# A change to a kernel

A Trainium2 kernel in raw Bass. Each change is traced through the code before it is run; then its result is given, and at the end why.

## The inputs

From the reference program:

~~~python
kernel_name = 'mk_seq_postln_d1_jaxref_r4_2c2746'
_drawn_inputs = setup_inputs
def setup_inputs(seed: int=0):
    np.random.seed(seed)
    _w = jnp.asarray
    def _L0_attn_setup():
        import jax, jax.numpy as jnp
        import numpy as np
        D_MODEL = 256
        NUM_HEADS = 16
        HEAD_DIM = D_MODEL // NUM_HEADS
        key = jax.random.key(seed)
        ks = jax.random.split(key, 5)
        B, S = (4, 512)
        x = jax.random.normal(ks[0], (B, S, D_MODEL), dtype=jnp.float32)
        scale = 1.0 / np.sqrt(D_MODEL)
        qkv_w = jax.random.normal(ks[1], (3 * D_MODEL, D_MODEL), dtype=jnp.float32) * scale
        qkv_b = jnp.zeros((3 * D_MODEL,), dtype=jnp.float32)
        out_w = jax.random.normal(ks[2], (D_MODEL, D_MODEL), dtype=jnp.float32) * scale
        out_b = jnp.zeros((D_MODEL,), dtype=jnp.float32)
        return {'x': x, 'qkv_w': qkv_w, 'qkv_b': qkv_b, 'out_w': out_w, 'out_b': out_b}
    _L0_attn_in = _L0_attn_setup()
    def _L0_ffn_setup():
        import jax, jax.numpy as jnp
        import numpy as np
        B, S, H = (2, 1024, 256)
        E, K, I = (8, 2, 352)
        key = jax.random.key(seed)
        ks = jax.random.split(key, 9)
        sc = 0.02
        return {'hidden_states': jax.random.normal(ks[0], (B, S, H), jnp.float32), 'gate_w': jax.random.normal(ks[1], (E, H), jnp.float32) * sc, 'w_gate': jax.random.normal(ks[2], (E, H, I), jnp.float32) * sc, 'w_up': jax.random.normal(ks[3], (E, H, I), jnp.float32) * sc, 'w_down': jax.random.normal(ks[4], (E, I, H), jnp.float32) * sc, 'sw_gate': jax.random.normal(ks[5], (H, I), jnp.float32) * sc, 'sw_up': jax.random.normal(ks[6], (H, I), jnp.float32) * sc, 'sw_down': jax.random.normal(ks[7], (I, H), jnp.float32) * sc, 'shared_gate_w': jax.random.normal(ks[8], (1, H), jnp.float32) * sc}
    _L0_ffn_in = _L0_ffn_setup()
    _d = {'L0_attn_x': _L0_attn_in['x'], 'L0_attn_qkv_w': _L0_attn_in['qkv_w'], 'L0_attn_qkv_b': _L0_attn_in['qkv_b'], 'L0_attn_out_w': _L0_attn_in['out_w'], 'L0_attn_out_b': _L0_attn_in['out_b'], 'L0_ffn_gate_w': _L0_ffn_in['gate_w'], 'L0_ffn_w_gate': _L0_ffn_in['w_gate'], 'L0_ffn_w_up': _L0_ffn_in['w_up'], 'L0_ffn_w_down': _L0_ffn_in['w_down'], 'L0_ffn_sw_gate': _L0_ffn_in['sw_gate'], 'L0_ffn_sw_up': _L0_ffn_in['sw_up'], 'L0_ffn_sw_down': _L0_ffn_in['sw_down'], 'L0_ffn_shared_gate_w': _L0_ffn_in['shared_gate_w']}
    _x0 = _d['L0_attn_x']
    _d['L0_attn_x'] = jax.random.normal(jax.random.fold_in(jax.random.key(seed), 1), (8, 1024, 256), dtype=_x0.dtype)
    del _x0
    return _d
def setup_inputs(seed=0):
    import zlib
    import numpy as np
    out = dict(_drawn_inputs(seed))
    spreads = {'L0_attn_qkv_b': (0.0, 0.1), 'L0_attn_out_b': (0.0, 0.1)}
    factors = {'L0_ffn_gate_w': 4.616,
     'L0_ffn_w_gate': 4.053,
     'L0_ffn_w_up': 4.014,
     'L0_ffn_w_down': 4.003,
     'L0_ffn_sw_gate': 5.509,
     'L0_ffn_sw_up': 5.466,
     'L0_ffn_sw_down': 5.456,
     'L0_ffn_shared_gate_w': 8.0}
    for name, (base, spread) in spreads.items():
        noise = np.random.default_rng([zlib.crc32(name.encode()), seed]).standard_normal(out[name].shape)
        drawn = base * np.exp(spread * noise) if base else spread * noise
        out[name] = jnp.asarray(drawn.astype(out[name].dtype))
    for name, factor in factors.items():
        out[name] = (out[name] * factor).astype(out[name].dtype)
    return out
~~~

## The kernel

This version passes the check below. Parts that the changes do not touch are left out, as marked.

~~~python
from contextlib import ExitStack
import concourse.bass as bass
from concourse import mybir
F32 = mybir.dt.float32
BF16 = mybir.dt.bfloat16
ALU = mybir.AluOpType
ACT = mybir.ActivationFunctionType
AX = mybir.AxisListType
P = 128
NH = 16
HD = 16
MM_N = 512
VW = 32
Q_PART = (0, 0, 0, 1, 1, 2)
K_PART = (0, 1, 2, 0, 1, 0)
KS = len(Q_PART) * HD
MROWS = 3
def hold(eng, passed, s, value):
    eng.wait_ge(s, value)
    eng.sem_inc(passed, 1)
def attention(nc, xT, wqkT, wvT, qk_b, v_b, ctx_out, qk_parts, blank, sem):
    B, D, S = xT.shape
    DK = D // P
    NT = S // P
    NHALF = S // MM_N
    NQK = 2 * D // P
    HT = P // HD
    RING = 8
    QC = S // 4
    SCALE = 1.0 / HD ** 0.5
    PAIRS = NH // 2
    NCH = NT + NQK * NHALF
    TILES = (0, 2, 1, 3)
    with ExitStack() as ctx:
        def sb(name, shape, dt=F32):
            return ctx.enter_context(nc.sbuf_tensor(name, shape, dt))
        def pb(name, shape, dt=F32):
            return ctx.enter_context(nc.psum_tensor(name, shape, dt))
        q_aug = sb("q_aug", [P, NH, S], BF16)
        k_aug = sb("k_aug", [P, NH, S], BF16)
        probs = sb("probs", [P, RING, S])
# ... lines 42 to 70 left out
        const = sem("const")
# ... lines 72 to 182 left out
        def _(pool):
            for m in (identf, identb, zeros):
                nc.gpsimd.memset(m[:, :], 0.0).then_inc(const, 1)
            nc.gpsimd.memset(v_st[:, :, :, HD + 1:VW], 0.0).then_inc(const, 1)
            nc.gpsimd.memset(v_st[:, :, :, HD:HD + 1], 1.0).then_inc(const, 1)
            pool.wait_ge(const, 5)
            nc.gpsimd.memset(k_aug[KS:KS + MROWS, :, :], -1.0).then_inc(const, 1)
            pool.wait_ge(const, 6)
            for m in (identf, identb):
                nc.gpsimd.affine_select(out=m[:, :], in_=m[:, :], compare_op=ALU.not_equal, fill=1.0,
                                        base=0, pattern=[[-1, P]], channel_multiplier=1).then_inc(const, 1)
            pool.sem_inc(v_staged, 1)
            def stage_v(b, h, k):
                n = b * NH + h
                pool.wait_ge(pv_done, 8 * n + 1)
                nc.gpsimd.tensor_tensor(v_st[:, k, :, 0:HD], v_sb[:, :, h * HD:(h + 1) * HD],
                                        zeros[:, 0:NT * HD].rearrange("p (t d) -> p t d", d=HD),
                                        ALU.add).then_inc(v_staged, 1)
            def batch(b, prep):
                pool.wait_ge(v_ev, NT * b + NT)
                stage_v(b, 0, 0)
                if prep:
                    for i in range(NQK):
                        stage_v(b, 2 * i + 1, 1)
                        split(nc.gpsimd, pool, b + 1, i, 0)
                        stage_v(b, 2 * i + 2, 0)
                        split(nc.gpsimd, pool, b + 1, i, 1)
                for h in range(9 if prep else 1, NH):
                    stage_v(b, h, h % 2)
            with pool.Fori(0, B - 1) as b:
                batch(b, True)
            batch(B - 1, False)
# ... lines 215 to 454 left out
def feed_forward(nc, x, ctx_in, outT, out_b, gatesT, w_gate, w_up, w_down, x1_rows, shared_rows, rows_in, rows_out, out, sem):
    T, D = x.shape
    NE = w_gate.shape[0] - 1
    FI = w_gate.shape[2]
    TT = T // P
    DK = D // P
    FCH = [(i, min(P, FI - i)) for i in range(0, FI, P)]
    NC = len(FCH)
    TOPK = 2
    ROUTED = rows_in.shape[0] // P
    UNITS = TT + ROUTED
    EPS = 1e-5
    U = 4
    NG = NE + 1
    assert TT % U == 0 and UNITS % U == 0
    def wait(eng, s, value):
        if not (isinstance(value, int) and value <= 0):
            eng.wait_ge(s, value)
    def pipeline(eng, step, behind):
        for t in range(2 * U):
            step(t, t % U, t // U)
        with eng.Fori(2, TT // U) as i:
            for k in range(U):
                step(i * U + k, k, i)
        for t in range(TT, TT + behind):
            step(t, t % U, t // U)
    def live(t):
        return not isinstance(t, int) or 0 <= t < TT
    HALF = TT // 2
    PHASES = ((0, HALF), (HALF, HALF + ROUTED), (HALF + ROUTED, UNITS))
    SEND, EXPERTS, SUM = range(3)
    LAST = HALF + ROUTED
    assert all(a % U == 0 for a, _ in PHASES)
    def units(eng, step, behind, peel=1):
        for ph, (a, b) in enumerate(PHASES):
# ... lines 490 to 496 left out
    def phase(u, ph):
        if not isinstance(u, int):
            return ph
        return next((p for p, (a, b) in enumerate(PHASES) if a <= u < b), None)
    def rows_of(u, ph):
        ph = phase(u, ph)
# ... lines 503 to 507 left out
    def tile_of(a, t):
        return a[bass.ds(t * P, P), :]
    def body(k, i, lag):
        return i + (k - lag) // U
    with ExitStack() as ctx:
        def sb(name, shape, dt=F32):
            return ctx.enter_context(nc.sbuf_tensor("ff_" + name, shape, dt))
        def pb(name, shape, dt=F32):
            return ctx.enter_context(nc.psum_tensor("ff_" + name, shape, dt))
        wg = sb("wg", [P, DK, NE + 1, FI])
        wu = sb("wu", [P, DK, NE + 1, FI])
        wd = sb("wd", [P, NC, NE + 1, D])
        wo = sb("wo", [P, DK, D])
        ob = sb("ob", [P, D])
        gates = sb("gates", [P, DK, NG])
        eps = sb("eps", [P, 1])
        minus_half = sb("minus_half", [P, 1])
        ident = sb("ident", [P, P])
        c_in = sb("c_in", [P, U, D])
        x_in = sb("x_in", [P, U, D])
        cT = sb("cT", [P, 2, DK, P])
        res = sb("res", [P, U, D])
        x1 = sb("x1", [P, U, D])
        x1T = sb("x1T", [P, 2, DK, P])
        stats = sb("stats", [P, U, 6])
        mv = sb("mv", [P, U, 2])
        std = sb("std", [P, U, 1])
        rstd = sb("rstd", [P, U, 1])
        logits = sb("logits", [P, TT, NG])
        wide = [P, TT, NE]
        probs = sb("router_probs", wide)
        rest = sb("router_rest", wide)
        first = sb("router_first", wide)
        second = sb("router_second", wide)
        score = sb("router_score", wide)
        order = sb("router_order", wide)
        chosen = sb("router_chosen", wide, BF16)
        scan = [sb(f"router_scan{i}", wide) for i in range(2)]
        place = sb("router_place", wide)
        tops = sb("router_tops", [P, 5, TT, 1])
        weights = sb("weights", [P, 3, TT, 1])
        pos = sb("pos", [P, TOPK, TT], mybir.dt.uint32)
        posf = sb("posf", [P, TOPK, TT])
        need_i = sb("need_i", [P, 2, NE], mybir.dt.int32)
        need = sb("need", [P, 4, NE])
        unit_no = sb("unit_no", [1, UNITS])
        unit_ex = sb("unit_ex", [1, 2, UNITS])
        unit_tab = sb("unit_tab", [1, UNITS], mybir.dt.int32)
        before = sb("before", [P, P], BF16)
        ones = sb("ones", [P, P], BF16)
        HC = NC * P
        u_in = sb("u_in", [P, U, D])
        uT = sb("uT", [P, 2, DK, P])
        silu = sb("silu", [P, 2, FI])
        hid = sb("hid", [P, 2, HC])
        hT = sb("hT", [P, 2, NC, P])
        u_out = sb("u_out", [P, U, D])
        to = sb("to", [P, U, TOPK, 2, 1], mybir.dt.uint32)
        wsl = sb("wsl", [P, U, 3, 2, 1])
        y_in = sb("y_in", [P, U, 2, TOPK, D])
        x_send = y_in[:, :, 0, :, :]
        s_in = sb("s_in", [P, U, D])
        sums = sb("sums", [P, U, 2, D])
        normed = sb("normed", [P, U, 2, D])
        stats2 = sb("stats2", [P, U, 2, 6])
        mv2 = sb("mv2", [P, U, 2, 2])
        veps = sb("veps", [P, U, 2, 1])
        rstd2 = sb("rstd2", [P, U, 2, 1])
        shift = sb("shift", [P, U, 2, 1])
        ps_t = pb("ps_t", [P, DK, P])
        ps_o = pb("ps_o", [P, D])
        ps_t2 = pb("ps_t2", [P, DK, P])
        ps_l = pb("ps_l", [P, 64])
        ps_g = pb("ps_g", [P, MM_N])
        ps_u = pb("ps_u", [P, MM_N])
        ps_h = pb("ps_h", [P, NC, P])
        ps_y = pb("ps_y", [P, MM_N])
        ct_banks = (ps_t[:, :, :], ps_g[:, 0:D].rearrange("p (d n) -> p d n", n=P))
        pr_banks = (ps_o[:, :], ps_u[:, 0:D])
        xt_banks = (ps_t2[:, :, :], ps_y[:, 0:D].rearrange("p (d n) -> p d n", n=P))
        lo_banks = (ps_l[:, 0:NG], ps_h[:, 0, 0:NG])
        small_in = sem("small_in")
        big_in = sem("big_in")
        const = sem("const")
        c_ld = [sem(f"c_ld{k}") for k in range(U)]
        x_ld = [sem(f"x_ld{k}") for k in range(U)]
# ... lines 594 to 601 left out
        xturn = sem("xturn")
        xt_ev = sem("xt_ev")
        logit = sem("logit")
        l_ev = sem("l_ev")
        rt = sem("rt")
# ... lines 607 to 610 left out
        ut_ev = sem("ut_ev")
        gu = sem("gu")
        silu_done = sem("silu_done")
        h_done = sem("h_done")
        hturn = sem("hturn")
        ht_ev = sem("ht_ev")
        down = sem("down")
        y_ev = sem("y_ev")
        y_st = [sem(f"y_st{k}") for k in range(U)]
        send_ld = [sem(f"send_ld{k}") for k in range(U)]
# ... lines 621 to 626 left out
        f_shift = sem("f_shift")
        f_norm = sem("f_norm")
        passed = sem("passed")
        o_st = [sem(f"o_st{k}") for k in range(U)]
        R_SUB = 2
        R_CHOSEN = R_SUB + 3 + 2 + 5 + 1 + 5 + 2 + TOPK + 1
        R_ALL = (R_CHOSEN + 1 + 2 * (TT.bit_length() - 1) + 2 + 5 + 2 * (NE.bit_length() - 1) + 3
                 + 2 * TOPK + 1 + 1 + NE + 1)
        F_SUMS, F_STEPS = 2 * TOPK, 2 * TOPK + 4
        block = ctx.enter_context(nc.Block())
        @block.sync
        def _(sp):
            sp.dma_start(wo[:, :, :], outT.rearrange("(c p) n -> p c n", p=P)).then_inc(small_in, 16)
            sp.dma_start(ob[:, :], out_b.partition_broadcast(P)).then_inc(small_in, 16)
            sp.dma_start(gates[:, :, :], gatesT.rearrange("(c p) n -> p c n", p=P)).then_inc(small_in, 16)
            def load_ctx(t, k):
                wait(sp, cturn, t - U + 1)
                sp.dma_start(c_in[:, k, :], tile_of(ctx_in, t)).then_inc(c_ld[k], 16)
            def load_x(t, k):
# ... lines 646 to 650 left out
            def first_part(t, k, i):
                if live(t):
                    load_ctx(t, k)
                if live(t - 1):
                    load_x(t - 1, (k - 1) % U)
                if live(t - 7):
                    store(t - 7, (k - 7) % U)
            def load_weights(e, k):
                one = bass.ds(e, 1)
                full = (NC - 1) * P
                if k < 2:
                    w, src = ((wg, w_gate), (wu, w_up))[k]
                    sp.dma_start(w[:, :, one, :].rearrange("p c e n -> p c (e n)"),
                                 src[one, :, :].rearrange("e (c p) n -> p (e c) n", p=P)).then_inc(big_in, 16)
                elif k == 2:
                    sp.dma_start(wd[:, 0:NC - 1, one, :].rearrange("p c e n -> p c (e n)"),
                                 w_down[one, 0:full, :].rearrange("e (c p) n -> p (e c) n", p=P)).then_inc(big_in, 16)
                else:
                    sp.dma_start(wd[0:FI - full, NC - 1, one, :].rearrange("p e n -> p (e n)"),
                                 w_down[one, full:FI, :].rearrange("e p n -> p (e n)")).then_inc(big_in, 16)
            for t in range(2 * U):
                first_part(t, t % U, t // U)
                if t >= U:
                    load_weights(NE, t % U)
            with sp.Fori(2, 2 + NE) as i:
                for k in range(U):
                    first_part(i * U + k, k, i)
                    load_weights(i - 2, k)
            with sp.Fori(2 + NE, TT // U) as i:
                for k in range(U):
                    first_part(i * U + k, k, i)
# ... lines 682 to 693 left out
            def load_shared(q, k):
                wait(sp, f_step, F_STEPS * (q - U) + 1)
                sp.dma_start(s_in[:, k, :], tile_of(shared_rows, q)).then_inc(s_ld[k], 16)
            def store_sums(q, k):
                sp.wait_ge(f_norm, 2 * q + 2)
                for h in range(2):
                    sp.dma_start(tile_of(out, q + h * HALF), normed[:, k, h, :]).then_inc(o_st[k], 16)
            for k in range(U):
                sp.wait_ge(x1_st[k], 16 * (TT // U) + 16)
            def unit(u, k, i, ph):
                if isinstance(u, int) and u == HALF:
                    for j in range(U):
                        sp.wait_ge(sent[j], 2 * TOPK * 16 * (HALF // U))
                if isinstance(u, int) and u == LAST:
                    for j in range(U):
                        sp.wait_ge(y_st[j], 16 * (HALF // U) + 16)
                if phase(u, ph) is not None:
                    load_unit(u, k, ph)
                if phase(u, ph) == SEND:
                    load_send(u, k, i)
                if phase(u - 4, ph) in (SEND, EXPERTS):
                    store_unit(u - 4, k, ph)
                if phase(u - 1, ph) == SUM:
                    load_shared(u - 1 - LAST, (k - 1) % U)
                if phase(u - 8, ph) == SUM:
                    store_sums(u - 8 - LAST, k)
            units(sp, unit, 8, peel=2)
            for k in range(U):
                sp.wait_ge(o_st[k], 2 * 16 * (HALF // U) + 16)
        @block.gpsimd
        def _(pool):
            nc.gpsimd.memset(ident[:, :], 0.0).then_inc(const, 1)
            nc.gpsimd.memset(before[:, :], 1.0).then_inc(const, 1)
            nc.gpsimd.memset(ones[:, :], 1.0).then_inc(const, 1)
            nc.gpsimd.memset(eps[:, :], EPS).then_inc(const, 1)
            nc.gpsimd.memset(minus_half[:, :], -0.5).then_inc(const, 1)
            nc.gpsimd.memset(hid[:, :, FI:HC], 0.0).then_inc(const, 1)
            pool.wait_ge(const, 6)
            nc.gpsimd.affine_select(out=ident[:, :], in_=ident[:, :], compare_op=ALU.not_equal, fill=1.0,
                                    base=0, pattern=[[-1, P]], channel_multiplier=1).then_inc(const, 1)
            nc.gpsimd.affine_select(out=before[:, :], in_=before[:, :], compare_op=ALU.is_gt, fill=0.0,
                                    base=0, pattern=[[1, P]], channel_multiplier=-1).then_inc(const, 1)
            nc.gpsimd.iota(order[:, :, :], pattern=[[0, TT], [-1, NE]], base=NE, channel_multiplier=0,
                           allow_small_or_imprecise_dtypes=True).then_inc(const, 1)
            nc.gpsimd.iota(unit_no[:, :], pattern=[[1, UNITS]], base=-HALF, channel_multiplier=0,
                           allow_small_or_imprecise_dtypes=True).then_inc(const, 1)
            pool.wait_ge(small_in, 48)
            def bias(t, k, i):
                pool.wait_ge(x_ld[k], 16 * (i + 1))
                nc.gpsimd.tensor_tensor(x_in[:, k, :], x_in[:, k, :], ob[:, :], ALU.add).then_inc(biased, 1)
            pipeline(pool, bias, 0)
            def send(u, k, i):
                pool.wait_ge(send_ld[k], 2 * 16 * (i + 1))
                hold(pool, passed, slot_done, 2 * u + 1)
                for h in range(2):
# ... lines 749 to 782 left out
                inverse(HALF - U + k, k)
        @block.scalar
        def _(act):
            act.wait_ge(const, 10)
            for s in (*y_st, *x1_st, *o_st):
                act.sem_inc(s, 16)
            def turned_ctx(t, k):
                act.wait_ge(cturn, t + 1)
                wait(act, proj, t - 1)
                nc.scalar.activation(cT[:, k % 2, :, :], ct_banks[k % 2], ACT.Copy).then_inc(c_ev, 1)
            def sqrt(t, k):
                act.wait_ge(r_step, 3 * t + 3)
                nc.scalar.activation(std[:, k, :], mv[:, k, 1:2], ACT.Sqrt, bias=eps[:, 0:1]).then_inc(std_done, 1)
            def turned_x1(t, k):
                act.wait_ge(xturn, t + 1)
                wait(act, logit, t - 1)
                nc.scalar.activation(x1T[:, k % 2, :, :], xt_banks[k % 2], ACT.Copy).then_inc(xt_ev, 1)
            def first_part(t, k, i):
                if live(t - 4):
                    turned_x1(t - 4, (k - 4) % U)
                if live(t):
                    turned_ctx(t, k)
                if live(t - 2):
                    sqrt(t - 2, (k - 2) % U)
            pipeline(act, first_part, 4)
            act.wait_ge(rt, R_SUB)
            nc.scalar.activation(probs[:, :, :], rest[:, :, :], ACT.Exp).then_inc(rexp, 1)
            nc.scalar.activation(tops[:, 4, :, :], logits[:, :, NE:NG], ACT.Exp, scale=-1.0).then_inc(rexp, 1)
            def turned_unit(u, k):
                act.wait_ge(uturn, u + 1)
                wait(act, gu, u - 1)
                nc.scalar.activation(uT[:, k % 2, :, :], ps_t[:, :, :], ACT.Copy).then_inc(ut_ev, 1)
            def gate(u, k):
                act.wait_ge(gu, u + 1)
                wait(act, h_done, u - 1)
                nc.scalar.activation(silu[:, k % 2, :], ps_g[:, 0:FI], ACT.Silu).then_inc(silu_done, 1)
            def turned_hidden(u, k):
                act.wait_ge(hturn, u + 1)
                wait(act, down, u - 1)
                nc.scalar.activation(hT[:, k % 2, :, :], ps_h[:, :, :], ACT.Copy).then_inc(ht_ev, 1)
            def result(u, k, i):
                act.wait_ge(down, u + 1)
                act.wait_ge(y_st[k], 16 * i + 16)
                nc.scalar.activation(u_out[:, k, :], ps_y[:, 0:D], ACT.Copy).then_inc(y_ev, 1)
            def normalise(q, k, i):
                act.wait_ge(f_shift, q + 1)
                act.wait_ge(o_st[k], 2 * 16 * i + 16)
                for h in range(2):
                    nc.scalar.activation(normed[:, k, h, :], sums[:, k, h, :], ACT.Identity,
                                         bias=shift[:, k, h, :], scale=rstd2[:, k, h, :]).then_inc(f_norm, 1)
            def unit(u, k, i, ph):
                if phase(u - 2, ph) is not None:
                    turned_hidden(u - 2, (k - 2) % U)
                if phase(u - 1, ph) is not None:
                    gate(u - 1, (k - 1) % U)
                if phase(u, ph) is not None:
                    turned_unit(u, k)
                if phase(u - 6, ph) == SUM:
                    normalise(u - 6 - LAST, (k - 6) % U, body(k, i, 6) - LAST // U)
                if phase(u - 2, ph) == EXPERTS:
                    result(u - 2, (k - 2) % U, body(k, i, 2))
            units(act, unit, 6, peel=2)
        @block.vector
        def _(dve):
            V = nc.vector
# ... lines 848 to 861 left out
            def normalise(t, k, i):
                dve.wait_ge(n_step, 2 * t + 1)
                wait(dve, x1_st[k], 16 * i + 16)
                wait(dve, xturn, t - U + 1)
                V.tensor_scalar(x1[:, k, :], res[:, k, :], mv[:, k, 0:1], rstd[:, k, 0:1],
                                ALU.subtract, ALU.mult).then_inc(n_step, 1)
# ... lines 868 to 871 left out
            def first_part(t, k, i):
                if live(t - 2):
                    residual(t - 2, (k - 2) % U)
                if live(t - 3):
                    inverse(t - 3, (k - 3) % U)
                if live(t - 5):
                    take_logits(t - 5, (k - 5) % U)
                if live(t - 2):
                    statistics(t - 2, (k - 2) % U)
                if live(t - 3):
                    normalise(t - 3, (k - 3) % U, body(k, i, 3))
                if live(t - 2):
                    variance(t - 2, (k - 2) % U)
            pipeline(dve, first_part, 5)
            n = [0]
            def r(op):
                n[0] += 1
                op.then_inc(rt, 1)
                dve.wait_ge(rt, n[0])
            def wide_of(a):
                return a.broadcast_to(wide)
            dve.wait_ge(l_ev, TT)
            lg = logits[:, :, 0:NE]
            r(V.tensor_reduce(tops[:, 0, :, :], lg, AX.X, ALU.max))
            r(V.tensor_tensor(rest[:, :, :], lg, wide_of(tops[:, 0, :, :]), ALU.subtract))
            assert n[0] == R_SUB
# ... lines 898 to 956 left out
            def slots(u, k, i, ph):
# ... lines 958 to 961 left out
                else:
                    wait(dve, got[k], 2 * TOPK * 16 * (i - LAST // U))
                    wait(dve, f_step, F_STEPS * (t - U) + F_SUMS)
                V.tensor_copy(to[:, k, :, :, :], split_pos(pos[:, :, :])[:, :, :, bass.ds(t, 1)]).then_inc(slot_done, 1)
                V.tensor_copy(wsl[:, k, :, :, :],
                              split_pos(weights[:, :, :, :].rearrange("p c t o -> p c (t o)"))[:, :, :, bass.ds(t, 1)]
                              ).then_inc(slot_done, 1)
            def hidden(u, k):
                dve.wait_ge(silu_done, u + 1)
                wait(dve, hturn, u - 1)
                V.tensor_tensor(hid[:, k % 2, 0:FI], silu[:, k % 2, :], ps_u[:, 0:FI], ALU.mult).then_inc(h_done, 1)
            def shared_result(u, k, i, ph):
                dve.wait_ge(down, u + 1)
                if ph == SEND:
# ... lines 976 to 1007 left out
            def unit(u, k, i, ph):
                p3 = phase(u - 3, ph)
                if p3 in (SEND, SUM):
                    shared_result(u - 3, (k - 3) % U, body(k, i, 3), p3)
                if phase(u - 4, ph) == SUM:
                    add_experts(u - 4 - LAST, k, i - 1 - LAST // U)
                if phase(u, ph) in (SEND, SUM):
                    slots(u, k, i, phase(u, ph))
                if phase(u - 1, ph) is not None:
                    hidden(u - 1, (k - 1) % U)
                if phase(u - 4, ph) == SUM:
                    statistics2(u - 4 - LAST, k)
                if phase(u - 6, ph) == SUM:
                    mean_shift(u - 6 - LAST, (k - 6) % U)
            units(dve, unit, 6, peel=2)
        @block.tensor
        def _(pe):
# ... lines 1025 to 1051 left out
            def first_part(t, k, i):
                if live(t - 4):
                    turn_x1(t - 4, (k - 4) % U)
                if live(t):
                    turn_ctx(t, k, i)
                if live(t - 1):
                    project(t - 1, (k - 1) % U)
                if live(t - 4):
                    route(t - 4, (k - 4) % U)
            pipeline(pe, first_part, 4)
            pe.wait_ge(const, 10)
            pe.wait_ge(rt, R_CHOSEN)
            flat = chosen[:, :, :].rearrange("p t e -> p (t e)")
            pe.matmul(ps_g[:, 0:TT * NE], before[:, :], flat, start=True, stop=True).then_inc(rcount, 1)
            pe.matmul(ps_u[:, 0:TT * NE], ones[:, :], flat, start=True, stop=True).then_inc(rcount, 1)
            def turn_unit(u, k, i):
                pe.wait_ge(u_ld[k], 16 * (i + 1))
                wait(pe, ut_ev, u)
                for d in range(DK):
                    mm = pe.transpose(ps_t[:, d, :], u_in[:, k, d * P:(d + 1) * P], ident[:, :])
                mm.then_inc(uturn, 1)
            def expert_of(u):
                return pe.value_load(unit_tab[0:1, bass.ds(u, 1)], min_val=0, max_val=NE)
            def gate_up(u, k, e):
                pe.wait_ge(ut_ev, u + 1)
                wait(pe, h_done, u)
                for w, bank in ((wg, ps_g), (wu, ps_u)):
                    for d in range(DK):
                        mm = pe.matmul(bank[:, 0:FI], uT[:, k % 2, d, :],
                                       w[:, d, bass.ds(e, 1), :].rearrange("p e n -> p (e n)"),
                                       start=(d == 0), stop=(d == DK - 1))
                mm.then_inc(gu, 1)
            def turn_hidden(u, k):
                pe.wait_ge(h_done, u + 1)
                wait(pe, ht_ev, u)
                for c in range(NC):
                    mm = pe.transpose(ps_h[:, c, :], hid[:, k % 2, c * P:(c + 1) * P], ident[:, :])
                mm.then_inc(hturn, 1)
            def project_down(u, k, e):
                pe.wait_ge(ht_ev, u + 1)
                wait(pe, y_ev, u)
                for c, (_, n) in enumerate(FCH):
                    mm = pe.matmul(ps_y[:, 0:D], hT[0:n, k % 2, c, :],
                                   wd[0:n, c, bass.ds(e, 1), :].rearrange("p e n -> p (e n)"),
                                   start=(c == 0), stop=(c == NC - 1))
                mm.then_inc(down, 1)
            def unit(u, k, i):
                before_last = expert_of(u - 2) if live_unit(u - 2) else None
                last = expert_of(u - 1) if live_unit(u - 1) else None
                if live_unit(u - 2):
                    turn_hidden(u - 2, (k - 2) % U)
                if live_unit(u - 1):
                    gate_up(u - 1, (k - 1) % U, last)
                if live_unit(u):
                    turn_unit(u, k, i)
                if live_unit(u - 2):
                    project_down(u - 2, (k - 2) % U, before_last)
            def live_unit(u):
                return not isinstance(u, int) or 0 <= u < UNITS
            pe.wait_ge(big_in, 16 * U * (NE + 1))
            pe.wait_ge(rt, R_ALL)
            for k in range(U):
                unit(k, k, 0)
            with pe.Fori(1, UNITS // U) as i:
                for k in range(U):
# ... lines 1117 to 1119 left out
_INS = ["x", "xT", "wqkT", "wvT", "qk_b", "v_b", "outT", "out_b", "gatesT", "w_gate", "w_up", "w_down"]
def build(nc, ins, out):
    B, D, S = ins["xT"].shape
    T = B * S
    NE = ins["w_gate"].shape[0] - 1
    TOPK = 2
    routed = T // P * TOPK + NE
    ctx_d = nc.dram_tensor("ctx_d", (B, S, D), F32).ap()
    qk_parts = nc.dram_tensor("qk_parts", (2, 3, D, S), BF16).ap()
    x1_rows = nc.dram_tensor("x1_rows", (T, D), F32).ap()
    shared_rows = nc.dram_tensor("shared_rows", (T // 2, D), F32).ap()
    rows_in = nc.dram_tensor("rows_in", (routed * P, D), F32).ap()
    rows_out = nc.dram_tensor("rows_out", (routed * P, D), F32).ap()
    for part in range(2):
        with ExitStack() as sems:
            def sem(name):
                return sems.enter_context(nc.semaphore(("at_", "ff_")[part] + name))
# ... lines 1137 to 1144 left out
def kernel(L0_attn_x, L0_attn_qkv_w, L0_attn_qkv_b, L0_attn_out_w, L0_attn_out_b, L0_ffn_gate_w, L0_ffn_w_gate,
# ... lines 1146 to 1150 left out
    B, S, D = x.shape
# ... lines 1152 to 1168 left out
    for name in _INS:
        arrays[name] = np.ascontiguousarray(arrays[name])
        ins[name] = nc.dram_tensor(f"in_{name}", arrays[name].shape, mybir.dt.from_np(arrays[name].dtype),
                                   kind="ExternalInput").ap()
    out = nc.dram_tensor("out", (B, S, D), F32, kind="ExternalOutput").ap()
# ... lines 1174 to 1177 left out
~~~

## The check

Each version is built for the chip and then run in the instruction-level simulator with its race detector on. The run must end, and the outputs must be finite and agree with the reference within bounds. A version can fail by a data race, a semaphore race, a deadlock, NaN or inf, wrong values, a read of memory that it has not written, or a refusal by the build. The simulator fills memory that was never written with NaN and refuses most reads of bytes that still belong to an earlier tile.

## Change 1, to the kernel above

~~~diff
--- before.py
+++ after.py
@@ -6,6 +6,7 @@
 ALU = mybir.AluOpType
 ACT = mybir.ActivationFunctionType
 AX = mybir.AxisListType
+F32R = mybir.dt.float32r
 P = 128
 NH = 16
 HD = 16
@@ -470,10 +471,15 @@
     def wait(eng, s, value):
         if not (isinstance(value, int) and value <= 0):
             eng.wait_ge(s, value)
-    def pipeline(eng, step, behind):
+    def pipeline(eng, step, behind, beside=None, until=2):
         for t in range(2 * U):
             step(t, t % U, t // U)
-        with eng.Fori(2, TT // U) as i:
+        if beside:
+            with eng.Fori(2, until) as i:
+                for k in range(U):
+                    step(i * U + k, k, i)
+                    beside(i, k)
+        with eng.Fori(until, TT // U) as i:
             for k in range(U):
                 step(i * U + k, k, i)
         for t in range(TT, TT + behind):
@@ -514,66 +520,73 @@
             return ctx.enter_context(nc.sbuf_tensor("ff_" + name, shape, dt))
         def pb(name, shape, dt=F32):
             return ctx.enter_context(nc.psum_tensor("ff_" + name, shape, dt))
-        wg = sb("wg", [P, DK, NE + 1, FI])
-        wu = sb("wu", [P, DK, NE + 1, FI])
-        wd = sb("wd", [P, NC, NE + 1, D])
-        wo = sb("wo", [P, DK, D])
-        ob = sb("ob", [P, D])
+        w_gu = [[sb(f"w_{m}_{part}", [P, DK, NE + 1, FI], F32R) for part in ("hi", "lo")] for m in ("gate", "up")]
+        w_dn = [sb(f"w_down_{part}", [P, NC, NE + 1, D], F32R) for part in ("hi", "lo")]
         gates = sb("gates", [P, DK, NG])
         eps = sb("eps", [P, 1])
         minus_half = sb("minus_half", [P, 1])
         ident = sb("ident", [P, P])
-        c_in = sb("c_in", [P, U, D])
-        x_in = sb("x_in", [P, U, D])
-        cT = sb("cT", [P, 2, DK, P])
-        res = sb("res", [P, U, D])
-        x1 = sb("x1", [P, U, D])
-        x1T = sb("x1T", [P, 2, DK, P])
         stats = sb("stats", [P, U, 6])
         mv = sb("mv", [P, U, 2])
         std = sb("std", [P, U, 1])
         rstd = sb("rstd", [P, U, 1])
-        logits = sb("logits", [P, TT, NG])
-        wide = [P, TT, NE]
-        probs = sb("router_probs", wide)
-        rest = sb("router_rest", wide)
-        first = sb("router_first", wide)
-        second = sb("router_second", wide)
-        score = sb("router_score", wide)
-        order = sb("router_order", wide)
-        chosen = sb("router_chosen", wide, BF16)
-        scan = [sb(f"router_scan{i}", wide) for i in range(2)]
-        place = sb("router_place", wide)
-        tops = sb("router_tops", [P, 5, TT, 1])
         weights = sb("weights", [P, 3, TT, 1])
         pos = sb("pos", [P, TOPK, TT], mybir.dt.uint32)
-        posf = sb("posf", [P, TOPK, TT])
-        need_i = sb("need_i", [P, 2, NE], mybir.dt.int32)
-        need = sb("need", [P, 4, NE])
-        unit_no = sb("unit_no", [1, UNITS])
-        unit_ex = sb("unit_ex", [1, 2, UNITS])
         unit_tab = sb("unit_tab", [1, UNITS], mybir.dt.int32)
         before = sb("before", [P, P], BF16)
         ones = sb("ones", [P, P], BF16)
-        HC = NC * P
-        u_in = sb("u_in", [P, U, D])
-        uT = sb("uT", [P, 2, DK, P])
-        silu = sb("silu", [P, 2, FI])
-        hid = sb("hid", [P, 2, HC])
-        hT = sb("hT", [P, 2, NC, P])
-        u_out = sb("u_out", [P, U, D])
         to = sb("to", [P, U, TOPK, 2, 1], mybir.dt.uint32)
         wsl = sb("wsl", [P, U, 3, 2, 1])
-        y_in = sb("y_in", [P, U, 2, TOPK, D])
-        x_send = y_in[:, :, 0, :, :]
-        s_in = sb("s_in", [P, U, D])
-        sums = sb("sums", [P, U, 2, D])
-        normed = sb("normed", [P, U, 2, D])
         stats2 = sb("stats2", [P, U, 2, 6])
         mv2 = sb("mv2", [P, U, 2, 2])
         veps = sb("veps", [P, U, 2, 1])
         rstd2 = sb("rstd2", [P, U, 2, 1])
         shift = sb("shift", [P, U, 2, 1])
+        def over(name, shape, dt=F32):
+            return area.enter_context(nc.sbuf_tensor("ff_" + name, shape, dt))
+        HC = NC * P
+        wide = [P, TT, NE]
+        with ExitStack() as area:
+            logits = over("logits", [P, TT, NG])
+            raw_gu = over("raw_gu", [P, 2, DK, FI])
+            raw_dn = over("raw_dn", [P, NC, D])
+            c_in = over("c_in", [P, U, D])
+            x_in = over("x_in", [P, U, D])
+            cT = over("cT", [P, 2, DK, P])
+            res = over("res", [P, U, D])
+            x1T = over("x1T", [P, 2, DK, P])
+            over("spare", [P, 2304 // 4])
+            x1 = over("x1", [P, U, D])
+            wo = over("wo", [P, DK, D])
+            ob = over("ob", [P, D])
+        with ExitStack() as area:
+            over("logits_again", [P, TT, NG])
+            probs = over("router_probs", wide)
+            rest = over("router_rest", wide)
+            first = over("router_first", wide)
+            second = over("router_second", wide)
+            score = over("router_score", wide)
+            order = over("router_order", wide)
+            chosen = over("router_chosen", wide, BF16)
+            scan = [over(f"router_scan{i}", wide) for i in range(2)]
+            place = over("router_place", wide)
+            tops = over("router_tops", [P, 5, TT, 1])
+            posf = over("posf", [P, TOPK, TT])
+            need_i = over("need_i", [P, 2, NE], mybir.dt.int32)
+            need = over("need", [P, 4, NE])
+            unit_no = over("unit_no", [1, UNITS])
+            unit_ex = over("unit_ex", [1, 2, UNITS])
+        with ExitStack() as area:
+            uT = [over(f"uT_{part}", [P, 2, DK, P], F32R) for part in ("hi", "lo")]
+            hT = [over(f"hT_{part}", [P, 2, NC, P], F32R) for part in ("hi", "lo")]
+            hid = over("hid", [P, 2, HC])
+            s_in = over("s_in", [P, U, D])
+            sums = over("sums", [P, U, 2, D])
+            normed = over("normed", [P, 2, 2, D])
+            u_in = over("u_in", [P, U, D])
+            y_in = over("y_in", [P, U, 2, TOPK, D])
+        u_out = sums[:, :, 0, :]
+        x_send = y_in[:, :, 0, :, :]
         ps_t = pb("ps_t", [P, DK, P])
         ps_o = pb("ps_o", [P, D])
         ps_t2 = pb("ps_t2", [P, DK, P])
@@ -587,7 +600,9 @@
         xt_banks = (ps_t2[:, :, :], ps_y[:, 0:D].rearrange("p (d n) -> p d n", n=P))
         lo_banks = (ps_l[:, 0:NG], ps_h[:, 0, 0:NG])
         small_in = sem("small_in")
-        big_in = sem("big_in")
+        w_ld = [sem(f"w_ld{k}") for k in range(U)]
+        w_hi_done = sem("w_hi_done")
+        w_lo_done = sem("w_lo_done")
         const = sem("const")
         c_ld = [sem(f"c_ld{k}") for k in range(U)]
         x_ld = [sem(f"x_ld{k}") for k in range(U)]
@@ -613,7 +628,9 @@
         silu_done = sem("silu_done")
         h_done = sem("h_done")
         hturn = sem("hturn")
+        ut_lo = sem("ut_lo")
         ht_ev = sem("ht_ev")
+        ht_lo = sem("ht_lo")
         down = sem("down")
         y_ev = sem("y_ev")
         y_st = [sem(f"y_st{k}") for k in range(U)]
@@ -627,13 +644,20 @@
         f_shift = sem("f_shift")
         f_norm = sem("f_norm")
         passed = sem("passed")
-        o_st = [sem(f"o_st{k}") for k in range(U)]
+        o_st = [sem(f"o_st{k}") for k in range(2)]
         R_SUB = 2
         R_CHOSEN = R_SUB + 3 + 2 + 5 + 1 + 5 + 2 + TOPK + 1
         R_ALL = (R_CHOSEN + 1 + 2 * (TT.bit_length() - 1) + 2 + 5 + 2 * (NE.bit_length() - 1) + 3
                  + 2 * TOPK + 1 + 1 + NE + 1)
         F_SUMS, F_STEPS = 2 * TOPK, 2 * TOPK + 4
         block = ctx.enter_context(nc.Block())
+        def quarter(e, k, part=None):
+            if k < 2:
+                return (raw_gu[:, k, :, :] if part is None else
+                        w_gu[k][part][:, :, bass.ds(e, 1), :].rearrange("p c e n -> p c (e n)"))
+            p, c = (slice(0, P), slice(0, NC - 1)) if k == 2 else (slice(0, FCH[-1][1]), slice(NC - 1, NC))
+            return (raw_dn[p, c, :] if part is None else
+                    w_dn[part][p, c, bass.ds(e, 1), :].rearrange("p c e n -> p c (e n)"))
         @block.sync
         def _(sp):
             sp.dma_start(wo[:, :, :], outT.rearrange("(c p) n -> p c n", p=P)).then_inc(small_in, 16)
@@ -656,26 +680,25 @@
                 if live(t - 7):
                     store(t - 7, (k - 7) % U)
             def load_weights(e, k):
+                if not isinstance(e, int):
+                    sp.wait_ge(w_lo_done, U * (e - 1) + k + 1)
                 one = bass.ds(e, 1)
                 full = (NC - 1) * P
                 if k < 2:
-                    w, src = ((wg, w_gate), (wu, w_up))[k]
-                    sp.dma_start(w[:, :, one, :].rearrange("p c e n -> p c (e n)"),
-                                 src[one, :, :].rearrange("e (c p) n -> p (e c) n", p=P)).then_inc(big_in, 16)
+                    src = (w_gate, w_up)[k][one, :, :].rearrange("e (c p) n -> p (e c) n", p=P)
                 elif k == 2:
-                    sp.dma_start(wd[:, 0:NC - 1, one, :].rearrange("p c e n -> p c (e n)"),
-                                 w_down[one, 0:full, :].rearrange("e (c p) n -> p (e c) n", p=P)).then_inc(big_in, 16)
+                    src = w_down[one, 0:full, :].rearrange("e (c p) n -> p (e c) n", p=P)
                 else:
-                    sp.dma_start(wd[0:FI - full, NC - 1, one, :].rearrange("p e n -> p (e n)"),
-                                 w_down[one, full:FI, :].rearrange("e p n -> p (e n)")).then_inc(big_in, 16)
+                    src = w_down[one, full:FI, :].rearrange("e p n -> p e n")
+                sp.dma_start(quarter(e, k), src).then_inc(w_ld[k], 16)
             for t in range(2 * U):
                 first_part(t, t % U, t // U)
                 if t >= U:
-                    load_weights(NE, t % U)
+                    load_weights(0, t % U)
             with sp.Fori(2, 2 + NE) as i:
                 for k in range(U):
                     first_part(i * U + k, k, i)
-                    load_weights(i - 2, k)
+                    load_weights(i - 1, k)
             with sp.Fori(2 + NE, TT // U) as i:
                 for k in range(U):
                     first_part(i * U + k, k, i)
@@ -697,7 +720,7 @@
             def store_sums(q, k):
                 sp.wait_ge(f_norm, 2 * q + 2)
                 for h in range(2):
-                    sp.dma_start(tile_of(out, q + h * HALF), normed[:, k, h, :]).then_inc(o_st[k], 16)
+                    sp.dma_start(tile_of(out, q + h * HALF), normed[:, k % 2, h, :]).then_inc(o_st[k % 2], 16)
             for k in range(U):
                 sp.wait_ge(x1_st[k], 16 * (TT // U) + 16)
             def unit(u, k, i, ph):
@@ -718,8 +741,8 @@
                 if phase(u - 8, ph) == SUM:
                     store_sums(u - 8 - LAST, k)
             units(sp, unit, 8, peel=2)
-            for k in range(U):
-                sp.wait_ge(o_st[k], 2 * 16 * (HALF // U) + 16)
+            for s in o_st:
+                sp.wait_ge(s, 16 * HALF + 16)
         @block.gpsimd
         def _(pool):
             nc.gpsimd.memset(ident[:, :], 0.0).then_inc(const, 1)
@@ -727,21 +750,23 @@
             nc.gpsimd.memset(ones[:, :], 1.0).then_inc(const, 1)
             nc.gpsimd.memset(eps[:, :], EPS).then_inc(const, 1)
             nc.gpsimd.memset(minus_half[:, :], -0.5).then_inc(const, 1)
-            nc.gpsimd.memset(hid[:, :, FI:HC], 0.0).then_inc(const, 1)
-            pool.wait_ge(const, 6)
+            pool.wait_ge(const, 5)
             nc.gpsimd.affine_select(out=ident[:, :], in_=ident[:, :], compare_op=ALU.not_equal, fill=1.0,
                                     base=0, pattern=[[-1, P]], channel_multiplier=1).then_inc(const, 1)
             nc.gpsimd.affine_select(out=before[:, :], in_=before[:, :], compare_op=ALU.is_gt, fill=0.0,
                                     base=0, pattern=[[1, P]], channel_multiplier=-1).then_inc(const, 1)
-            nc.gpsimd.iota(order[:, :, :], pattern=[[0, TT], [-1, NE]], base=NE, channel_multiplier=0,
-                           allow_small_or_imprecise_dtypes=True).then_inc(const, 1)
-            nc.gpsimd.iota(unit_no[:, :], pattern=[[1, UNITS]], base=-HALF, channel_multiplier=0,
-                           allow_small_or_imprecise_dtypes=True).then_inc(const, 1)
             pool.wait_ge(small_in, 48)
             def bias(t, k, i):
                 pool.wait_ge(x_ld[k], 16 * (i + 1))
                 nc.gpsimd.tensor_tensor(x_in[:, k, :], x_in[:, k, :], ob[:, :], ALU.add).then_inc(biased, 1)
             pipeline(pool, bias, 0)
+            pool.wait_ge(l_ev, TT)
+            nc.gpsimd.iota(order[:, :, :], pattern=[[0, TT], [-1, NE]], base=NE, channel_multiplier=0,
+                           allow_small_or_imprecise_dtypes=True).then_inc(const, 1)
+            nc.gpsimd.iota(unit_no[:, :], pattern=[[1, UNITS]], base=-HALF, channel_multiplier=0,
+                           allow_small_or_imprecise_dtypes=True).then_inc(const, 1)
+            pool.wait_ge(rt, R_ALL)
+            nc.gpsimd.memset(hid[:, :, FI:HC], 0.0).then_inc(const, 1)
             def send(u, k, i):
                 pool.wait_ge(send_ld[k], 2 * 16 * (i + 1))
                 hold(pool, passed, slot_done, 2 * u + 1)
@@ -783,7 +808,7 @@
                 inverse(HALF - U + k, k)
         @block.scalar
         def _(act):
-            act.wait_ge(const, 10)
+            act.wait_ge(const, 7)
             for s in (*y_st, *x1_st, *o_st):
                 act.sem_inc(s, 16)
             def turned_ctx(t, k):
@@ -804,31 +829,34 @@
                     turned_ctx(t, k)
                 if live(t - 2):
                     sqrt(t - 2, (k - 2) % U)
-            pipeline(act, first_part, 4)
+            def high_part(i, k):
+                act.wait_ge(w_ld[k], 16 * (i - 1))
+                nc.scalar.activation(quarter(i - 2, k, 0), quarter(i - 2, k), ACT.Copy).then_inc(w_hi_done, 1)
+            pipeline(act, first_part, 4, high_part, NE + 3)
             act.wait_ge(rt, R_SUB)
             nc.scalar.activation(probs[:, :, :], rest[:, :, :], ACT.Exp).then_inc(rexp, 1)
             nc.scalar.activation(tops[:, 4, :, :], logits[:, :, NE:NG], ACT.Exp, scale=-1.0).then_inc(rexp, 1)
             def turned_unit(u, k):
                 act.wait_ge(uturn, u + 1)
                 wait(act, gu, u - 1)
-                nc.scalar.activation(uT[:, k % 2, :, :], ps_t[:, :, :], ACT.Copy).then_inc(ut_ev, 1)
+                nc.scalar.activation(uT[0][:, k % 2, :, :], ps_t[:, :, :], ACT.Copy).then_inc(ut_ev, 1)
             def gate(u, k):
                 act.wait_ge(gu, u + 1)
-                wait(act, h_done, u - 1)
-                nc.scalar.activation(silu[:, k % 2, :], ps_g[:, 0:FI], ACT.Silu).then_inc(silu_done, 1)
+                wait(act, hturn, u - 1)
+                nc.scalar.activation(hid[:, k % 2, 0:FI], ps_g[:, 0:FI], ACT.Silu).then_inc(silu_done, 1)
             def turned_hidden(u, k):
                 act.wait_ge(hturn, u + 1)
                 wait(act, down, u - 1)
-                nc.scalar.activation(hT[:, k % 2, :, :], ps_h[:, :, :], ACT.Copy).then_inc(ht_ev, 1)
+                nc.scalar.activation(hT[0][:, k % 2, :, :], ps_h[:, :, :], ACT.Copy).then_inc(ht_ev, 1)
             def result(u, k, i):
                 act.wait_ge(down, u + 1)
                 act.wait_ge(y_st[k], 16 * i + 16)
                 nc.scalar.activation(u_out[:, k, :], ps_y[:, 0:D], ACT.Copy).then_inc(y_ev, 1)
             def normalise(q, k, i):
                 act.wait_ge(f_shift, q + 1)
-                act.wait_ge(o_st[k], 2 * 16 * i + 16)
+                act.wait_ge(o_st[k % 2], 2 * 16 * (2 * i + k // 2) + 16)
                 for h in range(2):
-                    nc.scalar.activation(normed[:, k, h, :], sums[:, k, h, :], ACT.Identity,
+                    nc.scalar.activation(normed[:, k % 2, h, :], sums[:, k, h, :], ACT.Identity,
                                          bias=shift[:, k, h, :], scale=rstd2[:, k, h, :]).then_inc(f_norm, 1)
             def unit(u, k, i, ph):
                 if phase(u - 2, ph) is not None:
@@ -882,7 +910,11 @@
                     normalise(t - 3, (k - 3) % U, body(k, i, 3))
                 if live(t - 2):
                     variance(t - 2, (k - 2) % U)
-            pipeline(dve, first_part, 5)
+            def low_part(i, k):
+                dve.wait_ge(w_hi_done, U * (i - 2) + k + 1)
+                V.tensor_tensor(quarter(i - 2, k, 1), quarter(i - 2, k), quarter(i - 2, k, 0).bitcast(F32),
+                                ALU.subtract).then_inc(w_lo_done, 1)
+            pipeline(dve, first_part, 5, low_part, NE + 3)
             n = [0]
             def r(op):
                 n[0] += 1
@@ -891,6 +923,7 @@
             def wide_of(a):
                 return a.broadcast_to(wide)
             dve.wait_ge(l_ev, TT)
+            dve.wait_ge(const, 9)
             lg = logits[:, :, 0:NE]
             r(V.tensor_reduce(tops[:, 0, :, :], lg, AX.X, ALU.max))
             r(V.tensor_tensor(rest[:, :, :], lg, wide_of(tops[:, 0, :, :]), ALU.subtract))
@@ -968,8 +1001,15 @@
                               ).then_inc(slot_done, 1)
             def hidden(u, k):
                 dve.wait_ge(silu_done, u + 1)
-                wait(dve, hturn, u - 1)
-                V.tensor_tensor(hid[:, k % 2, 0:FI], silu[:, k % 2, :], ps_u[:, 0:FI], ALU.mult).then_inc(h_done, 1)
+                V.tensor_tensor(hid[:, k % 2, 0:FI], hid[:, k % 2, 0:FI], ps_u[:, 0:FI], ALU.mult).then_inc(h_done, 1)
+            def unit_low(u, k):
+                dve.wait_ge(ut_ev, u + 1)
+                V.tensor_tensor(uT[1][:, k % 2, :, :], ps_t[:, :, :], uT[0][:, k % 2, :, :].bitcast(F32),
+                                ALU.subtract).then_inc(ut_lo, 1)
+            def hidden_low(u, k):
+                dve.wait_ge(ht_ev, u + 1)
+                V.tensor_tensor(hT[1][:, k % 2, :, :], ps_h[:, :, :], hT[0][:, k % 2, :, :].bitcast(F32),
+                                ALU.subtract).then_inc(ht_lo, 1)
             def shared_result(u, k, i, ph):
                 dve.wait_ge(down, u + 1)
                 if ph == SEND:
@@ -1013,8 +1053,12 @@
                     add_experts(u - 4 - LAST, k, i - 1 - LAST // U)
                 if phase(u, ph) in (SEND, SUM):
                     slots(u, k, i, phase(u, ph))
+                if phase(u - 2, ph) is not None:
+                    hidden_low(u - 2, (k - 2) % U)
                 if phase(u - 1, ph) is not None:
                     hidden(u - 1, (k - 1) % U)
+                if phase(u, ph) is not None:
+                    unit_low(u, k)
                 if phase(u - 4, ph) == SUM:
                     statistics2(u - 4 - LAST, k)
                 if phase(u - 6, ph) == SUM:
@@ -1059,41 +1103,43 @@
                 if live(t - 4):
                     route(t - 4, (k - 4) % U)
             pipeline(pe, first_part, 4)
-            pe.wait_ge(const, 10)
             pe.wait_ge(rt, R_CHOSEN)
             flat = chosen[:, :, :].rearrange("p t e -> p (t e)")
             pe.matmul(ps_g[:, 0:TT * NE], before[:, :], flat, start=True, stop=True).then_inc(rcount, 1)
             pe.matmul(ps_u[:, 0:TT * NE], ones[:, :], flat, start=True, stop=True).then_inc(rcount, 1)
             def turn_unit(u, k, i):
                 pe.wait_ge(u_ld[k], 16 * (i + 1))
-                wait(pe, ut_ev, u)
+                wait(pe, ut_lo, u)
                 for d in range(DK):
                     mm = pe.transpose(ps_t[:, d, :], u_in[:, k, d * P:(d + 1) * P], ident[:, :])
                 mm.then_inc(uturn, 1)
             def expert_of(u):
                 return pe.value_load(unit_tab[0:1, bass.ds(u, 1)], min_val=0, max_val=NE)
+            THREE = ((1, 0), (0, 1), (0, 0))
             def gate_up(u, k, e):
-                pe.wait_ge(ut_ev, u + 1)
+                pe.wait_ge(ut_lo, u + 1)
                 wait(pe, h_done, u)
-                for w, bank in ((wg, ps_g), (wu, ps_u)):
-                    for d in range(DK):
-                        mm = pe.matmul(bank[:, 0:FI], uT[:, k % 2, d, :],
-                                       w[:, d, bass.ds(e, 1), :].rearrange("p e n -> p (e n)"),
-                                       start=(d == 0), stop=(d == DK - 1))
+                for w, bank in zip(w_gu, (ps_g, ps_u)):
+                    for n, (a, b) in enumerate(THREE):
+                        for d in range(DK):
+                            mm = pe.matmul(bank[:, 0:FI], uT[a][:, k % 2, d, :],
+                                           w[b][:, d, bass.ds(e, 1), :].rearrange("p e n -> p (e n)"),
+                                           start=(n == d == 0), stop=(n == 2 and d == DK - 1))
                 mm.then_inc(gu, 1)
             def turn_hidden(u, k):
                 pe.wait_ge(h_done, u + 1)
-                wait(pe, ht_ev, u)
+                wait(pe, ht_lo, u)
                 for c in range(NC):
                     mm = pe.transpose(ps_h[:, c, :], hid[:, k % 2, c * P:(c + 1) * P], ident[:, :])
                 mm.then_inc(hturn, 1)
             def project_down(u, k, e):
-                pe.wait_ge(ht_ev, u + 1)
+                pe.wait_ge(ht_lo, u + 1)
                 wait(pe, y_ev, u)
-                for c, (_, n) in enumerate(FCH):
-                    mm = pe.matmul(ps_y[:, 0:D], hT[0:n, k % 2, c, :],
-                                   wd[0:n, c, bass.ds(e, 1), :].rearrange("p e n -> p (e n)"),
-                                   start=(c == 0), stop=(c == NC - 1))
+                for n, (a, b) in enumerate(THREE):
+                    for c, (_, rows) in enumerate(FCH):
+                        mm = pe.matmul(ps_y[:, 0:D], hT[a][0:rows, k % 2, c, :],
+                                       w_dn[b][0:rows, c, bass.ds(e, 1), :].rearrange("p e n -> p (e n)"),
+                                       start=(n == c == 0), stop=(n == 2 and c == NC - 1))
                 mm.then_inc(down, 1)
             def unit(u, k, i):
                 before_last = expert_of(u - 2) if live_unit(u - 2) else None
@@ -1108,8 +1154,9 @@
                     project_down(u - 2, (k - 2) % U, before_last)
             def live_unit(u):
                 return not isinstance(u, int) or 0 <= u < UNITS
-            pe.wait_ge(big_in, 16 * U * (NE + 1))
+            pe.wait_ge(w_lo_done, U * (NE + 1))
             pe.wait_ge(rt, R_ALL)
+            pe.wait_ge(const, 10)
             for k in range(U):
                 unit(k, k, 0)
             with pe.Fori(1, UNITS // U) as i:
~~~

### Trace

1. The diff, in order.
- `F32R` is added. `pipeline` gains `beside`/`until`.
- Weights become hi/lo F32R pairs `w_gu`, `w_dn`. Three stacked `area` scopes put first-part, router and unit buffers over the same SBUF bytes. `u_out` becomes `sums[:, :, 0, :]`, and `silu` goes.
- `big_in` becomes `w_ld[k]`, `w_hi_done`, `w_lo_done`. `ut_lo` and `ht_lo` are new. `o_st` drops to 2.
- `quarter` names raw or split pieces. SP `load_weights` goes through raw buffers. `store_sums` uses `k % 2`.
- Pool moves the iotas behind `l_ev` and the `hid` memset behind `R_ALL`. Act waits `const` 7.
- Act gains `high_part` and DVE `low_part`, `unit_low`, `hidden_low`. `gate` and `hidden` work in place in `hid`.
- PE runs three products per matmul and waits `ut_lo`/`ht_lo`, `w_lo_done`, and `const` 10 later.

2. Space. TT=64, NE=8, FI=352, NC=3, DK=2, UNITS=200, HALF=32, LAST=168. Per partition, `w_gu` is 4 x 25344 = 101376 and `w_dn` 2 x 27648 = 55296, together 156672. The small ones: gates 72, eps and minus_half 8, ident 512, stats/mv/std/rstd 160, weights 768, pos 512, unit_tab 800, before and ones 512, to 64, wsl 96, stats2 192, mv2 64, veps/rstd2/shift 96; sum 3856. The largest area is the third: uT 4096, hT 6144, hid 3072, s_in 4096, sums 8192, normed 4096, u_in 4096, y_in 16384 = 50176. The total is 210704 against about 212,800 usable (the Trainium skill's SBUF page: 224 KiB less 16 KiB of scratch). About 2,100 remain for padding, so it fits.

3. Offsets inside the area.
- First part: logits 0-2304, raw_gu to 7936, raw_dn to 11008, c_in to 15104, x_in to 19200, cT to 21248, res to 25344, x1T to 27392, spare to 29696, x1 29696-33792, wo to 35840, ob to 36864.
- Router: logits_again 0-2304, then probs to unit_ex, ending at 26144.
- Units: uT 0-4096, hT to 10240, hid to 13312, s_in to 17408, sums to 25600, normed to 29696, u_in 29696-33792, y_in to 50176.
So `x1[:, k]` and `u_in[:, k]` are the same bytes, and `y_in` covers `wo` and `ob`.

4. Weight staging. SP loads e=0 in its prologue. At i=2 it loads e=1 after `w_lo_done` >= k+1; at i=10, e=8 after 4*7+k+1. Act at i=2 waits `w_ld[k]` 16 and splits e=0; at i=10 it waits 144 and splits e=8. DVE waits `w_hi_done` 4(i-2)+k+1. The total is 36, matching `U * (NE + 1)`. Is there a cycle? SP at tile t issues `load_ctx(t)`, `load_x(t - 1)` and `store(t - 7)` before the weight wait. DVE's `normalise(t - 3)` needs just the store of t-7. No cycle.

5. Operands. `quarter` for k=3 gives [96, 1, 256], like the `"e p n -> p e n"` source. Rows 96:128 of the last `w_dn` chunk stay unwritten, and matmuls read `0:rows`. Both matmul operands are F32R, written by Act or DVE in that dtype. DVE's subtractions have one PSUM input at most. The start and stop flags are true once per bank and group.

6. Constants. Five memsets and two selects give 7; two iotas 9; the `hid` memset 10. DVE waits 9 before the router. Pool's iotas need `l_ev` 64, incremented earlier by DVE. PE's wait for `ident` in the first part lies in left-out lines.

7. Unit PSUM and buffers. `unit_low` reads `ps_t` after `ut_ev`, and PE rewrites it only after `wait(pe, ut_lo, u)`. The same holds for `ps_h` and `ht_lo`. Act rewrites `uT[0]` after `gu` of unit u-2, which followed `ut_lo`. `gate` waits `hturn` before overwriting `hid`. PE step u needs `hidden_low(u - 2)` only at `project_down`; DVE reaches that after Act's `turned_hidden`. These close.

8. `normed` with two slots. For q=4i+k the slot has had 2i+k//2 earlier tiles, and `2 * 16 * (2 * i + k // 2) + 16` counts exactly those plus the seed. The last wait, 16*32+16, is 16 tiles of 32 plus 16. SP's `store_sums(u - 8)` for q-2 falls in the same u as Act's `normalise(u - 6)`; Act's `turned_unit(u)` precedes it, so DVE is not blocked.

9. `u_out` over `sums`. Whether SUM's first write of `sums[:, k, 0]` follows the last expert stores depends on `shared_result`, `add_experts` and the fetch, which are left out. Open, not counted.

10. Router over first part. `rest`, `probs` and `second` cover raw buffers whose last reader is DVE's `low_part`, ordered before the router by `dve.wait_ge(l_ev, TT)`, which waits for a later DVE increment; Act's reads precede `w_hi_done`. `order` covers `c_in`, consumed before `l_ev` 64. uT, hT and `hid` are written after `pe.wait_ge(rt, R_ALL)` or Pool's own such wait.

11. `y_in` over `wo` and `ob`. PE's last `project` precedes DVE's residual, then `normalise`, the store of x1 and SP's `sp.wait_ge(x1_st[k], 16 * (TT // U) + 16)`. Bias is on the same chain. Ordered.

12. `u_in` over `x1`. SP passes the `x1_st` waits and loads units 0 to 3 into `u_in[:, 0..3]`, formerly a separate buffer. x1 slots 0 to 3 then hold tiles 60 to 63. They have two readers: the store DMA and PE's `turn_x1`. The `x1_st` wait covers the store. What orders PE's transposes? DVE's own reuse of a slot has both `wait(dve, x1_st[k], 16 * i + 16)` and `wait(dve, xturn, t - U + 1)`, so the store alone was not treated as covering PE.

13. Could an indirect chain help? DVE step 66 runs `take_logits(61)` before `normalise(63)`, whose `n_step` precedes the store. Logits of 61 come from PE's route of 61, after `turn_x1(61)`. So tiles 60 and 61 are covered. `take_logits(62)` is in step 67 and 63's in step 68, after the last `normalise`. No printed SP wait names `xturn`, `xt_ev`, `logit` or `l_ev`. Units 2 and 3 have no earlier `uturn` to wait on. Thus the DMA writes to `u_in[:, 2]` and `u_in[:, 3]` are unordered with PE's reads of x1 tiles 62 and 63. `load_unit` and `store` are partly left out, but the diff adds no wait there, and the old separate buffers needed none.

14. Weighing. Space, counts and the split products hold. The firm finding is the missing order between PE's last two `turn_x1` reads and SP's first unit loads. PE will often finish earlier in time, but no semaphore says so, and a race detector looks for that order. The forecast is a data race in SBUF at the handover from the first part to the units; the remaining hope is an unseen `xturn` wait on SP.

Verdict before the run: it fails with a data race (chance of passing: 27 in 100).

### Result

The version failed with a data race.

~~~text
RaceCondition: Single-core race (core 0)
WRITE(ff_u_in) without proper synchronization with prior op READ(ff_x1) which is PE instruction #9337, but this WRITE is only synchronized with PE instructions through #9336. The current op is SDMA packets on HWDGE queue of SP (qSPDynamicHW) engines 0,1,2,3,4,5,6,7,8,9,10,11,12,13,14,15 (#1009 on engine 0).
Prior Instruction I-9037 :  PE Matmult wait:S[ff_xt_ev]>=61 out=[dt.float32@ff_ps_t2_set:[[256, 128], [1, 128]]] in=[dt.float32@ff_ident_set:[[128, 128], [1, 128]], dt.float32@ff_x1_set+512:[[1024, 128], [1, 128]]] start_tensor_calc=True stop_tensor_calc=True is_transpose=True tile_size=(128, 128) tile_position=(0, 0) 
Current Instruction I-5490 :  SP DMACopy out=[dt.float32@ff_u_in_set+512:[[1024, 128], [1, 256]]] in=[dt.float32@x1_rows_set+65536:[[256, 128], [1, 256]]] queue=qSPDynamicHW mode=Copy oob_is_err=True cce_op=AluOpType.bypass single_packet=False ant_dge_precooked=True  update:S[ff_u_ld2]+=16
~~~

## Trying a fix

Steps 12 and 13 found it. `ff_x1_set+512` is slot 2 and PE's I-9037 waits `ff_xt_ev` >= 61, so it likely turns tile 62; SP's write of `ff_u_in_set+512` is ordered only through PE #9336. SP needs the whole `xturn` count, `TT`, before any unit load.

~~~diff
--- before.py
+++ after.py
@@ -724,4 +724,5 @@
             for k in range(U):
                 sp.wait_ge(x1_st[k], 16 * (TT // U) + 16)
+            sp.wait_ge(xturn, TT)
             def unit(u, k, i, ph):
                 if isinstance(u, int) and u == HALF:
~~~

Act's `act.wait_ge(xturn, t + 1)` shows one increment a tile, so 64 covers the transposes of tiles 62 and 63 and both unit loads. PE's last `turn_x1` needs DVE and Act only, whose needed stores SP has already issued, so no cycle appears. No space is added. The remaining risk is a fault hidden so far: `u_out` over `sums`, whose waits are partly left out, or float32r accuracy. The patch more likely passes than not. Chance of passing: 76 in 100.

The patched version passed the check.

The run confirms that the forecast's doubts, `u_out` over `sums` and float32r accuracy, did not fail the check; the patched version was not run on a chip. The patch cures the fault. It gives up overlap of the first unit loads with PE's last turns: slots 0 and 1 were already ordered. A wait ahead of `load_unit` for units 2 and 3 would also do. "needs DVE and Act only" guesses at `turn_x1`, which is left out.

## Why change 1 failed

A write must be synchronised with another engine's prior read of those bytes, as the message puts it for this pair. Before change 1, `u_in` and `x1` had separate bytes, so no wait was needed. PE matmuls finish in program order by the Trainium skill's TensorE page, so the full count covers every turn, given that the unprinted `turn_x1` increments on its last transpose.

A chip could be harmed too: the Trainium skill's overview calls unsynchronised access to one memory a real hazard, although PE may well have finished before the load lands. Not run.

The trace in hindsight. The verdict was right. Steps 12 and 13 decided it. Step 4 is false twice. "at i=10, e=8" for SP: `sp.Fori(2, 2 + NE)` ends at i=9, where `load_weights(i - 1, k)` gives e=8; i=10 is right for Act. "needs just the store of t-7": `normalise` also waits `n_step` and `xturn`. Neither touches the verdict. Steps 6, 9, 11, 12 and 13 leaned on left-out bodies such as `take_logits`, `residual` and `load_unit`. The patched version's pass settles step 9's doubt about `u_out` over `sums`, for the simulator. The slot 3 clash with tile 63 is not in the message.

To carry over. When a change lays one buffer over another, list every reader and writer of the old one and find, for its last tiles, the wait or chain of waits that orders each before the new writer. A wait on the store DMA does not by itself cover PE's read of the same tile; for tiles 60 and 61 the chain through `take_logits(61)` did.
